# A change to a kernel

A Trainium2 kernel in raw Bass. Each change is traced through the code before it is run; then its result is given, and at the end why.

## The inputs

From the reference program:

~~~python
kernel_name = 'mk_pixart_seq_d4_seqx_r8_c75a26'
~~~

The reference program's inputs, by name, type and shape:

~~~text
x: float32 [16, 256, 128]
ctx_1024: float32 [16, 1601, 128]
cond_1024: float32 [16, 128]
L0_xcond_Wq: float32 [128, 128]
L0_xcond_bq: float32 [128]
L0_xcond_Wkv: float32 [128, 256]
L0_xcond_bkv: float32 [256]
L0_xcond_Wp: float32 [128, 128]
L0_xcond_bp: float32 [128]
L0_xcond_Wss_q: float32 [128, 256]
L0_xcond_bss_q: float32 [256]
L0_xcond_Wss_kv: float32 [128, 256]
L0_xcond_bss_kv: float32 [256]
L1_xcond_adaln_w: float32 [128, 768]
L1_xcond_adaln_b: float32 [768]
L1_xcond_qkv_w: float32 [128, 384]
L1_xcond_qkv_b: float32 [384]
L1_xcond_sa_proj_w: float32 [128, 128]
L1_xcond_sa_proj_b: float32 [128]
L1_xcond_q_w: float32 [128, 128]
L1_xcond_q_b: float32 [128]
L1_xcond_kv_w: float32 [128, 256]
L1_xcond_kv_b: float32 [256]
L1_xcond_ca_proj_w: float32 [128, 128]
L1_xcond_ca_proj_b: float32 [128]
L1_xcond_fc1_w: float32 [128, 512]
L1_xcond_fc1_b: float32 [512]
L1_xcond_fc2_w: float32 [512, 128]
L1_xcond_fc2_b: float32 [128]
L2_xcond_W_mod: float32 [128, 768]
L2_xcond_b_mod: float32 [768]
L2_xcond_W_qkv: float32 [128, 384]
L2_xcond_b_qkv: float32 [384]
L2_xcond_W_proj: float32 [128, 128]
L2_xcond_b_proj: float32 [128]
L2_xcond_W_qc: float32 [128, 128]
L2_xcond_b_qc: float32 [128]
L2_xcond_W_kvc: float32 [128, 256]
L2_xcond_b_kvc: float32 [256]
L2_xcond_W_cproj: float32 [128, 128]
L2_xcond_b_cproj: float32 [128]
L2_xcond_W_mlp1: float32 [128, 512]
L2_xcond_b_mlp1: float32 [512]
L2_xcond_W_mlp2: float32 [512, 128]
L2_xcond_b_mlp2: float32 [128]
L3_xcond_ln_gamma: float32 [128]
L3_xcond_ln_beta: float32 [128]
L3_xcond_Wq: float32 [128, 128]
L3_xcond_Wk: float32 [128, 128]
L3_xcond_Wv: float32 [128, 128]
L3_xcond_router_W: float32 [384, 3]
L3_xcond_router_b: float32 [3]
L3_xcond_e_w1: float32 [3, 384, 256]
L3_xcond_e_b1: float32 [3, 256]
L3_xcond_e_w2: float32 [3, 256, 128]
L3_xcond_e_b2: float32 [3, 128]
L3_xcond_gate_w1: float32 [384, 128]
L3_xcond_gate_b1: float32 [128]
L3_xcond_gate_w2: float32 [128, 128]
L3_xcond_gate_b2: float32 [128]
L3_xcond_out_w: float32 [128, 128]
L3_xcond_out_b: float32 [128]
~~~

## The kernel

This version passes the check below. Parts that the changes do not touch are left out, as marked.

~~~python
import numpy as np
import concourse.bass as bass
from concourse import mybir
from contextlib import ExitStack
B, N, D = 16, 256, 128
S = 1601
H, HD = 16, 8
EARLY = 3
G = 4
NG = H // G
NPAIR = NG // 2
STEP = 16
R9 = 9 * HD
MR = 96
NR = 16
# ... lines 16 to 19 left out
FULL = S // 128
LAST = S - FULL * 128
LN_EXP = "natural_log_exp_and_others"
CHUNKS = [(0, 401), (401, 400), (801, 400), (1201, 400)]
SPANS = [(0, 401), (400, 401), (800, 401), (1200, 401)]
CROSS_TILES = [128] * FULL + [LAST]
SELF_TILES = [128, 128]
M_L0 = dict(scq=0, shq=1, sck=2, shk=3)
M_L1 = dict(sh_a=4, sc_a=5, g_a=6, sh_m=7, sc_m=8, g_m=9)
M_L2 = dict(sh_a=10, sc_a=11, g_a=12, sh_m=13, sc_m=14, g_m=15)
NMOD = 16
MOD_SCALES = (0, 2, 5, 8, 11, 14)
# ... lines 32 to 39 stand in the diff
    main = [("mean", D), ("pick", 2 * G), ("ident", D), ("eps5", 1), ("eps6", 1), ("one", 1)]
    for a in ATT:
        main += [(a + "wq", D), (a + "wk", D), (a + "wv", D), (a + "wp", NPAIR * D), (a + "bv", NPAIR),
                 (a + "bq", 1), (a + "bk", 1), (a + "bp", 1)]
    for m in MLP:
# ... lines 45 to 58 left out
class Count:
    def __init__(self, start, per, batches):
        self.start, self.per, self.batches = dict(start), per, batches
    def at(self, name, b, k):
        return self.start.get(name, 0) + b * self.per[name] + k
    def after(self):
        return {n: self.start.get(n, 0) + self.batches * p for n, p in self.per.items()}
class Phase:
    def __init__(self, name, start, before):
        self.name, self.before = name, before
        self.cross = name in ("a0", "c1", "c2")
        self.raw = name == "c1"
        self.tiles = CROSS_TILES if self.cross else SELF_TILES
        self.nt = len(self.tiles)
        self.nk = sum(self.tiles)
        self.eps = "eps5" if name == "a0" else "eps6"
        self.mod = {"a0": (0, 1), "s1": (5, 4), "s2": (11, 10)}.get(name)
# ... lines 76 to 78 left out
        self.nm = G * len(SPANS) if self.cross else G // 2
        ctx = self.cross and not self.raw
        if self.cross:
            self.prep = ["mean", "square", "var", "norm", "q"]
            if ctx:
# ... lines 84 to 97 stand in the diff
            ctx_rstd=1 if ctx else 0, ctx_offset=1 if ctx else 0, ctx_normed=1 if ctx else 0,
            split_stored=16 + 16 * len(self.key_stores), stream_done=1 if self.gate is not None else 0,
            **{"packed_loaded%d" % g: 112 if self.cross else 64 for g in range(NG)}), B)
        self.shift_tile = self.nt - 2 if self.cross else self.nt - 1
    def after(self):
        return self.c.after()
    def maximum_at(self, slot):
        t, n = slot
        spread = max(n - 2, 1)
        return [j for j in range(self.nm) if min(j * spread // self.nm, n - 1) == t]
    def early(self, first, end):
# ... lines 109 to 115 stand in the diff
                at.update(v1=36, v2=40, v3=42)
# ... lines 117 to 123 stand in the diff
                          k0=4, k1=4, k2=5, k3=5, v0=6, v1=6, v2=7, v3=7)
        return [(at[n], "prep", n) for n in sorted(self.prep, key=lambda n: at[n])]
def head_rows():
    cross, own = [(h, h * S, (h + 1) * S) for h in range(1, G)], [(h, h * N, (h + 1) * N) for h in range(G)]
    return [[(2 * h + 2, c0, c1, 1.0) for h, c0, c1 in cross] + [(2, G * N, S, 1.0)] +
# ... lines 129 to 131 left out
class Element:
    def __init__(self, ph, b, prev, nxt, misc):
        self.ph, self.b, self.prev, self.nxt, self.misc = ph, b, prev, nxt, misc
        pieces = []
        if ph is None:
            if nxt:
                pieces += [(0, "prep", n) for n in nxt[0].prep]
            if prev:
                pieces += [(0, "post", n) for n in ("d", "e", "y")]
        else:
            if prev:
                at = dict(d=3, e=5, y=9) if ph.cross else dict(d=1, e=3, y=4)
                pieces += [(at[n], "post", n) for n in at]
            if nxt:
# ... lines 146 to 152 stand in the diff
    def group(self, g):
        return (self.ph, self.b, g) if g < NG else (*self.nxt, g - NG) if self.nxt else None
    def maxima(self, g, t):
        ahead, far, nt = self.group(g + 1), self.group(g + 2), self.ph.nt
        if not self.ph.cross or not ahead or not ahead[0].cross:
            return [(*ahead, j) for j in ahead[0].maximum_at((t, nt))] if ahead else []
        if t >= nt - EARLY:
            p = t - (nt - EARLY)
            return [(*far, j) for j in far[0].early(p, p + 1)] if far and far[0].cross else []
        return [(*ahead, j) for j in ahead[0].early(t + EARLY, t + EARLY + 1)]
    def maxima_behind(self, g, t):
        if self.ph.cross or g < NG - 1 or t < self.ph.nt - 1 or not self.nxt or not self.nxt[0].cross:
            return []
        return [(*self.nxt, 1, j) for j in self.nxt[0].early(0, EARLY)]
    def owner(self, role):
        return {"post": self.prev, "prep": self.nxt}[role]
    def use(self, role, name):
        return self.misc + self.uses.index((role, name))
    def here(self, slot):
        found = [(r, n) for s, r, n in self.pieces if s == slot]
        if found and found[0] in [("rows", "r%d" % g) for g in range(NG)]:
            return [], found
        return found[:1], found[1:]
def elements(ph, misc, chained, follows):
    last = B - 1
    out = {}
    out["before"] = None if chained else Element(None, None, None, (ph, 0), misc)
    misc += 0 if chained else len(out["before"].uses)
    out["first"] = Element(ph, 0, (chained, last) if chained else None, (ph, 1), misc)
    misc += len(out["first"].uses)
# ... lines 183 to 193 left out
        self.mod, self.gate = ((8, 7), 9) if name == "m1" else ((14, 13), 15)
# ... lines 195 to 199 left out
class LastPhase:
    def __init__(self, start):
# ... lines 202 to 207 left out
        nt = len(CROSS_TILES)
        one.update(l_max=2 * len(CHUNKS), l_maxed=2 * len(CHUNKS), l_scores=nt, l_probs=nt, l_pv=nt, l_acc=nt, l_pb=2,
                   l_pbc=2)
        self.c = Count({}, one, B)
        two = dict.fromkeys("""l_biases l_g2 l_tanh l_gate l_out l_delta l_stream""".split(), 1)
        two.update(l_hidden=7, l_silu=7, l_expert=3, l_w=3, l_routed=3)
        self.c2 = Count({}, two, B // 2)
        self.tail = dict(sum=1, spread=3, ev=5, logits=7, pb0=10, pb1=12)
        self.maxima = {4 + j: j for j in range(2 * len(CHUNKS))}
    def run(self, engine, loop, step, experts):
        step(0, 0, False, True)
        step(1, 1, True, True)
        with loop(engine, 1, B // 2 - 1) as i:
            step(i * 2, 0, True, True)
            experts(i + -1)
            step(i * 2 + 1, 1, True, True, i + -1)
        step(B - 2, 0, True, True)
        experts(B // 2 - 2)
        step(B - 1, 1, True, False, B // 2 - 2)
def build(nc, xT, ctxN, ctxT, wmod, wmain, w3, outT, phases):
# ... lines 228 to 230 left out
    start = dict(probs_full=3, pv_done=2, heads_copied=2)
# ... lines 232 to 234 left out
    for name in phases:
        before = plan[-1] if plan and isinstance(plan[-1], Phase) else None
        plan.append(Phase(name, start, before) if name in ATT else
                    MlpPhase(name, start) if name in MLP else LastPhase(start))
        if name != "l3":
            start = {**start, **plan[-1].after()}
    misc = 0
    for k, ph in enumerate(plan):
        if isinstance(ph, Phase):
# ... lines 244 to 263 stand in the diff
        return full_at.get((ph.before.name, B - 1, NG - 1)) if ph.before else None
    stream_total = {k: (ph.misc_after, ph.after().get("stream_done", 0) if not isinstance(ph, LastPhase) else 0)
                    for k, ph in enumerate(plan)}
    ctx = ExitStack()
    with ctx:
        def sb(name, shape, dt):
            return ctx.enter_context(nc.sbuf_tensor(name, shape, dt))
        sems = {}
        def sem(name):
            if name not in sems:
                sems[name] = ctx.enter_context(nc.semaphore(name))
            return sems[name]
        def wait(eng, name, n):
            if not (isinstance(n, int) and n <= 0):
                eng.wait_ge(sem(name), n)
# ... lines 279 to 281 left out
        KP = [sb("KP%d" % g, [128, G * S], bf16) for g in range(NG)]
        QP = [sb("QP%d" % g, [128, G * N], bf16) for g in range(NG)]
# ... lines 284 to 288 left out
        KSF = sb("KSF", [D, 3 * S + 1], bf16)
        KS = KSF[:, 0:3 * S].rearrange("p (r k) -> p r k", r=3)
        QS = sb("QS", [D, 3, N], bf16)
        REST = sb("REST", [D, N + S], f32)
# ... lines 293 to 318 left out
        MP = [ctx.enter_context(nc.psum_tensor("pair%d" % k, [128, 1024], f32)) for k in range(2)]
        OB, MISC = [ctx.enter_context(nc.psum_tensor("bank%d" % k, [128, 512], f32)) for k in (6, 7)]
        bank = SC + [MP[k][:, c:c + 512] for k in range(2) for c in (0, 512)] + [OB, MISC]
# ... lines 322 to 334 left out
        def wait_apart(eng, name, n):
            eng.wait_ge(sem(name), n)
            eng.sem_inc(sem("passed"), 1)
        def stream_ready(eng, ph):
            if ph is not None:
                wait(eng, "misc_free", ph.misc_after)
                wait(eng, "stream_done", ph.after().get("stream_done", 0))
        def before(ph):
# ... lines 343 to 380 left out
        def mlp_tensor(pe, ph):
            at = ph.c.at
            stream_ready(pe, before(ph))
            def mean(u):
                if u >= 2:
                    pe.wait_ge(sem("mlp_centered"), at("mlp_centered", u - 2, 1))
                nc.tensor.matmul(bank[u % 2][:, :], w("mean"), unit(X, u), start=True, stop=True).then_inc(
                    sem("mlp_mean"), 1)
            def var(u):
# ... lines 390 to 392 left out
                nc.tensor.matmul(bank[2 + u % 2][:, :], w("mean"), SQU[u % SETS], start=True, stop=True).then_inc(
# ... lines 394 to 413 left out
        def mlp_scalar(act, ph):
            at = ph.c.at
            def square(u):
# ... lines 417 to 438 left out
        def mlp_vector(dve, ph):
            at = ph.c.at
            def center(u):
# ... lines 442 to 444 left out
                nc.vector.tensor_tensor(XCU[u % SETS], unit(X, u), bank[u % 2][:, :], ALU.subtract).then_inc(
                    sem("mlp_centered"), 1)
            def norm(u):
# ... lines 448 to 476 left out
        def last_sync(sp, ph):
            at, at2 = ph.c.at, ph.c2.at
            def load(b, r):
                sp.dma_start(CTX_T[r][:, 0:S], ctxT[ds(b, 1)].rearrange("o d s -> (o d) s")).then_inc(
# ... lines 481 to 485 left out
            def store(i):
                sp.wait_ge(sem("l_stream"), at2("l_stream", i, 1))
                sp.dma_start(outT[:, ds(i * 2 * N, 2 * N)], X[:, ds(i * 2 * N, 2 * N)]).then_inc(
# ... lines 489 to 493 left out
            for r in range(2):
                sp.wait_ge(sem("l_pv"), at("l_pv", r, len(CROSS_TILES)))
                load(2 + r, r)
            with loop(sp, 1, B // 2 - 1) as i:
                for r in range(2):
                    sp.wait_ge(sem("l_pv"), at("l_pv", i * 2 + r, len(CROSS_TILES)))
# ... lines 500 to 503 left out
            sp.wait_ge(sem("out_stored"), 16 * (B // 2))
        def last_tensor(pe, ph):
# ... lines 506 to 517 left out
            def mean(u):
                if u >= 2:
                    pe.wait_ge(sem("l_centered"), at0("l_centered", u - 2, 1))
                nc.tensor.matmul(bank[u % 2][:, :], w("mean"), unit(X, u), start=True, stop=True).then_inc(
                    sem("l_mean"), 1)
            def project(u, name, need, free, first, lhsT, rhs):
# ... lines 524 to 526 left out
                nc.tensor.matmul(bank[first + u % 2][:, :], lhsT, rhs, start=True, stop=True).then_inc(sem(name), 1)
# ... lines 528 to 537 left out
            def maximum(b, r, j):
                if j == 0:
                    pe.wait_ge(sem("l_query"), at("l_query", b, 1))
                    pe.wait_ge(sem("l_ctxT%d" % r), (b - r) * 8 + 16)
                    wait(pe, "l_rowed", at("l_rowed", b, 0))
                else:
                    wait(pe, "l_maxed", at("l_maxed", b, j - len(MB) + 1))
# ... lines 545 to 547 left out
            def rows(b, r):
# ... lines 549 to 553 left out
            def tail(b, r, t):
                if t == ph.tail["sum"]:
                    pe.wait_ge(sem("l_acc"), at("l_acc", b, len(CROSS_TILES)))
                    wait(pe, "l_pbc", at("l_pbc", b, 0))
# ... lines 558 to 593 left out
            def step(b, r, prev, ahead, done=None):
                kn, kT = CTX_N[r], CTX_T[r]
                if done is not None:
                    pe.wait_ge(sem("l_w"), at2("l_w", done, 3))
                for t in range(len(CROSS_TILES) + 1):
# ... lines 599 to 601 left out
                    if t < len(CROSS_TILES):
                        kt, v = CROSS_TILES[t], r * len(CROSS_TILES) + t
                        wait(pe, "l_probs", at("l_probs", b, t - 1))
# ... lines 605 to 608 left out
                    if t:
                        kt, v = CROSS_TILES[t - 1], r * len(CROSS_TILES) + t - 1
                        if t == 1:
                            wait(pe, "l_heads", at("l_heads", b, 0))
# ... lines 613 to 617 left out
                    if ahead and t in ph.maxima:
                        if done is not None and ph.maxima[t] == 0:
                            pe.wait_ge(sem("l_tanh"), at2("l_tanh", done, 1))
                        if done is not None and ph.maxima[t] == 1:
                            pe.wait_ge(sem("l_delta"), at2("l_delta", done, 1))
# ... lines 623 to 656 left out
        def last_scalar(act, ph):
# ... lines 658 to 678 left out
            def tail(b, r, t):
                half = slice(r * N, (r + 1) * N)
# ... lines 681 to 689 left out
            def step(b, r, prev, ahead, done=None):
                for t, kt in enumerate(CROSS_TILES):
                    v = r * len(CROSS_TILES) + t
                    wait(act, "l_pv", at("l_pv", b, t - 1))
                    wait(act, "l_acc", at("l_acc", b, t - 1))
# ... lines 695 to 698 left out
                wait(act, "l_weighed", at("l_weighed", b, 0))
# ... lines 700 to 721 left out
        def last_vector(dve, ph):
# ... lines 723 to 739 left out
            def norms():
                for u in range(B // 2 + 4):
                    if u < B // 2:
# ... lines 743 to 745 left out
                        nc.vector.tensor_tensor(XCU[u % SETS], unit(X, u), bank[u % 2][:, :], ALU.subtract).then_inc(
# ... lines 747 to 765 left out
            def maximum(b, r, j):
                qt, c = j // len(CHUNKS), j % len(CHUNKS)
                after_b(b, "l_max", j + 1)
                nc.vector.tensor_reduce(MX[:, qt, c:c + 1], MB[j % 3][:, 0:CHUNKS[c][1]], AX.X, ALU.max).then_inc(
                    sem("l_maxed"), 1)
            def shifts(b, r):
# ... lines 772 to 777 left out
                nc.vector.tensor_tensor(NMB[r][:, 0:2, 1], NMF[:, 0:2], NMB[r][:, 0:2, 0], ALU.subtract).then_inc(
                    sem("l_shift_low"), 1)
            def tail(b, r, t):
# ... lines 781 to 790 left out
                elif t == ph.tail["logits"]:
# ... lines 792 to 800 left out
                    nc.vector.tensor_tensor(LT[:, 1, :].rearrange("p (t e) -> p t e", e=E3),
                                            LT[:, 0, :].rearrange("p (t e) -> p t e", e=E3),
                                            LT[:, 3, 0:2].unsqueeze(2).to_broadcast([128, 2, E3]),
                                            ALU.subtract).then_inc(sem("l_lsub"), 1)
# ... lines 805 to 815 left out
            def step(b, r, prev, ahead, done=None):
# ... lines 817 to 873 left out
        def _(sp):
            sp.dma_start(WM[:, :], wmod).then_inc(sem("wmod_loaded"), 16)
            first = COLS["s1wq"][0]
            sp.dma_start(W[:, 0:first], wmain[:, 0:first]).then_inc(sem("weights_loaded"), 16)
            sp.dma_start(X[:, 0:2 * N], xT[:, 0:2 * N]).then_inc(sem("x_loaded"), 16)
            def load_context(el, used):
                ph, b = el.nxt
                wait(sp, "misc_full", used)
                if ph.raw:
                    sp.dma_start(CT[:, 0:S], ctxT[ds(b, 1)].rearrange("o d s -> (o d) s")).then_inc(
                        sem("ctx_loaded"), 16)
                else:
                    sp.dma_start(CN[:, 0:FULL, :], ctxN[ds(b, 1), 0:FULL * 128, :].rearrange(
                        "o (p t) d -> (o p) t d", t=FULL)).then_inc(sem("ctx_loaded"), 16)
                    sp.dma_start(CN[0:LAST, FULL, :], ctxN[ds(b, 1), FULL * 128:S, :].rearrange(
                        "o p d -> (o p) d")).then_inc(sem("ctx_loaded"), 16)
            prepared = []
            def prepare(el, then=None):
                ph, b = el.nxt
                at = ph.c.at
                prepared.append(el)
                if ph.cross and (len(prepared) == 1 or not prepared[-2].nxt[0].cross):
                    load_context(el, el.misc)
                if el is plan[0].el["before"]:
                    sp.dma_start(X[:, 2 * N:B * N], xT[:, 2 * N:B * N]).then_inc(sem("rest_loaded"), 16)
                    sp.dma_start(W[:, first:NW], wmain[:, first:NW]).then_inc(sem("rest_loaded"), 16)
                for g in range(NG):
                    wait(sp, "packed_loaded%d" % g, at("packed_loaded%d" % g, b, 0))
                sp.wait_ge(sem("low_done"), at("low_done", b, 1))
# ... lines 903 to 909 stand in the diff
                for g in range(NG):
                    if then and then.nxt[0] is ph and g == (NG - 1 if ph.raw else NG - 2):
                        load_context(then, el.use("prep", "v3" if ph.raw else "t3") + 1)
                    if el.ph is None:
                        sp.wait_ge(sem("packs_set"), 2)
                        stream_ready(sp, before(ph))
                    else:
                        sp.wait_ge(sem("scores_full"), el.ph.c.at("scores_full", el.b, 2 * el.ph.nt * (g + 1)))
                    heads = 1 if ph.cross else G
                    for h in range(0, G, heads):
                        sp.dma_start(KP[g][0:R9, h * ph.nk:(h + heads) * ph.nk],
                                     kscr[:, G * g + h:G * g + h + heads, :].rearrange("r h k -> r (h k)").unsqueeze(
                                         1).to_broadcast([3 * HD, 3, heads * ph.nk])).then_inc(
                            sem("packed_loaded%d" % g), 16)
                    for r in range(3):
                        sp.dma_start(QP[g][24 * r:24 * r + 24, :],
                                     scr_q[:, :, G * g:G * g + G, :].rearrange("a d h q -> d a (h q)")).then_inc(
                            sem("packed_loaded%d" % g), 16)
            sp.wait_ge(sem("cleared"), 1)
            every = []
            for ph in plan:
                if isinstance(ph, Phase):
                    every += [ph.el["before"]] if ph.el["before"] else []
                    every += [ph.el["first"]] + [ph.el["middle"](i) for i in range(1, B - 1)]
                    every += [ph.el["last"]] if ph.el["last"].nxt else []
            for ph in plan:
                if isinstance(ph, Phase):
                    for el in every:
                        if el.ph is ph or el is ph.el["before"]:
                            k = every.index(el)
                            then = every[k + 1] if k + 1 < len(every) else None
                            prepare(el, then if then and then.nxt[0].cross else None)
                    if ph.name == "c2" and "l3" in phases:
                        stream_ready(sp, ph)
                        sp.dma_start(W3A, w3[:, 0:SPLIT3]).then_inc(sem("last_weights"), 16)
                        sp.dma_start(W3B, w3[:, SPLIT3:NW3]).then_inc(sem("last_weights"), 16)
                elif isinstance(ph, LastPhase):
                    last_sync(sp, ph)
            if not isinstance(plan[-1], LastPhase):
                stream_ready(sp, plan[-1])
                sp.dma_start(outT, X[:, :]).then_inc(sem("out_stored"), 16)
                sp.wait_ge(sem("out_stored"), 16)
        @block.tensor
        def _(pe):
# ... lines 954 to 969 left out
            def row_products(ph, g, out):
                c = 8 if ph.cross else 0
                for qt in range(2):
                    last = nc.tensor.matmul(out[MR:MR + NR, qt * 128:(qt + 1) * 128], NMB[g % 2][:, qt, c:c + NR],
                                            IDB[:, :], start=True, stop=True)
                return last
            def piece(el, role, name, cols=128):
                if name in NO_BANK:
                    return
                use = el.use(role, name)
                wait(pe, "misc_free", use)
                if role == "rows":
                    ph, b, g = el.group(int(name[1]) + 1)
                    pe.wait_ge(sem("shift_ready"), ph.c.at("shift_ready", b, g + 1))
                    row_products(ph, g, MISC).then_inc(sem("misc_full"), 1)
# ... lines 985 to 987 left out
                if name == "mean":
                    if ph.before and ph.before.gate is not None:
                        pe.wait_ge(sem("stream_done"), ph.before.c.at("stream_done", b, 1))
                    last = strips_of(cols, MISC[:, 0:N], w("mean"), xcols(b))
                elif name == "var":
                    pe.wait_ge(sem("squared"), at("squared", b, 1))
                    last = strips_of(cols, MISC[:, 0:N], w("mean"), SQ[:, 0:N])
                elif name == "q":
                    done = "normed" if ph.mod else "unit_done"
                    pe.wait_ge(sem(done), at(done, b, 1))
# ... lines 998 to 1000 left out
                elif name[0] == "t":
                    j = int(name[1])
                    pe.wait_ge(sem("ctx_normed"), at("ctx_normed", b, 1))
                    for k, t in enumerate(range(4 * j, min(4 * j + 4, ph.nt))):
                        last = nc.tensor.transpose(MISC[:, k * 128:(k + 1) * 128], CN[:, t, :], w("ident"))
                elif name[0] == "k":
                    c0, n = CHUNKS[int(name[1])]
# ... lines 1008 to 1010 left out
                elif name[0] == "v":
                    src = CT if ph.cross else XM
                    for k, t in enumerate(range(4 * int(name[1]), min(4 * int(name[1]) + 4, ph.nt))):
                        kt = ph.tiles[t]
                        last = strips_of(cols, MISC[0:kt, k * D:(k + 1) * D], src[:, t * 128:t * 128 + kt], w(ph.name + "wv"))
                elif name == "d":
# ... lines 1017 to 1019 left out
                elif name == "e":
# ... lines 1021 to 1023 left out
                elif name == "y":
                    for p in range(NPAIR):
                        last = strips_of(cols, MISC[:, 0:N], w(ph.name + "wp", p * D, D), ON[:, p * N:(p + 1) * N],
                                         start=(p == 0), stop=(p == NPAIR - 1))
                last.then_inc(sem("misc_full"), 1)
# ... lines 1029 to 1035 stand in the diff
                    c0 = h * ph.nk + t * 128
                    last = strips_of(cols, SC[half][0:kt, k * N:(k + 1) * N], KP[g][:, c0:c0 + kt],
                                     QP[g][:, h * N:(h + 1) * N])
                last.then_inc(sem("scores_full"), 1)
            def maximum(ph, b, g, j, cols=128):
                at = ph.c.at
# ... lines 1042 to 1048 stand in the diff
                        h, qt, (c0, n) = j // 4, j // 2 % 2, SPANS[j % 2 * 2 + k]
                        last = strips_of(cols, MP[j % 2][:, k * 512:k * 512 + n],
                                         QP[g][0:MR, h * N + qt * 128:h * N + qt * 128 + 128],
                                         KP[g][0:MR, h * ph.nk + c0:h * ph.nk + c0 + n])
                    else:
                        h = 2 * j + k
                        for qt in range(2):
                            last = strips_of(cols, MP[j % 2][:, (2 * qt + k) * N:(2 * qt + k + 1) * N],
                                             QP[g][0:MR, h * N + qt * 128:h * N + qt * 128 + 128],
                                             KP[g][0:MR, h * ph.nk:(h + 1) * ph.nk])
# ... lines 1059 to 1065 stand in the diff
                    pe.wait_ge(sem("values_packed"), at("values_packed", b, g + 1))
                    if g % 2 == 0:
                        pe.wait_ge(sem("heads_copied"), at("heads_copied", b, g // 2))
                pe.wait_ge(sem("probs_full"), at("probs_full", b, 2 * (g * ph.nt + t + 1)))
                for h in range(G):
                    last = nc.tensor.matmul(OB[32 * h:32 * h + STEP + HD + 1, 0:N], VA[g % 2][0:kt, t, h, :],
                                            P[(g * ph.nt + t) % 2][0:kt, h * N:(h + 1) * N],
                                            start=(g % 2 == 0 and t == 0), stop=(g % 2 == 1 and t == ph.nt - 1))
                last.then_inc(sem("pv_done"), 1)
            def element(el):
                ph, b = el.ph, el.b
                last_tile = (el.prev[0], el.prev[1], NG - 1, el.prev[0].nt - 1) if el.prev else None
                for g in range(NG):
                    ahead = el.group(g + 1)
                    for t in range(ph.nt):
# ... lines 1081 to 1089 stand in the diff
                        for piece_ in among:
                            piece(el, *piece_, first if piece_[1] in SHORT else 128)
                        scores(ph, b, g, t, 1, first)
                        for j in js[third:2 * third]:
                            maximum(*j, first)
# ... lines 1095 to 1097 left out
                        for j in js[2 * third:]:
                            maximum(*j, then)
                        if ahead and not ph.cross and t == ph.shift_tile:
                            shift_rows(*ahead)
                        for piece_ in behind:
                            piece(el, *piece_, then if piece_[1] in SHORT else 128)
                        for j in el.maxima_behind(g, t):
                            maximum(*j)
            for ph in plan:
                if isinstance(ph, Phase):
                    if ph.el["before"]:
                        stream_ready(pe, before(ph))
                        for piece_ in sum(ph.el["before"].here(0), []):
                            piece(ph.el["before"], *piece_)
                        pe.wait_ge(sem("packs_set"), 2)
# ... lines 1113 to 1139 left out
        def _(act):
# ... lines 1141 to 1145 left out
            def piece(el, role, name):
                if role == "rows":
                    return
                ph, b = el.owner(role)
                at = ph.c.at
                use = None if name in NO_BANK else el.use(role, name)
                if name == "square":
                    act.wait_ge(sem("misc_free"), el.use(role, "mean") + 1)
                    nc.scalar.activation(SQ[:, 0:N], XC[:, 0:N], ACT.Square).then_inc(sem("squared"), 1)
                elif name == "var":
                    act.wait_ge(sem("misc_full"), use + 1)
                    nc.scalar.activation(LG[:, 0:N], MISC[:, 0:N], ACT.Ln, bias=w(ph.eps)).then_inc(sem("misc_free"), 1)
                    act.wait_ge(sem("misc_free"), use + 1)
                    nc.scalar.activation(RSTD[:, 0:N], LG[:, 0:N], ACT.Exp, scale=-0.5).then_inc(sem("rstd_done"), 1)
                elif name == "ctx_scale":
                    if ph.name == "a0":
                        act.wait_ge(sem("stats_done"), at("stats_done", b, 1))
                    nc.scalar.activation(CL[:, :], MV[:, b, :, 1], ACT.Ln, bias=w(ph.eps)).then_inc(sem("ctx_log"), 1)
                    act.wait_ge(sem("ctx_log"), at("ctx_log", b, 1))
                    nc.scalar.activation(CR[:, :], CL[:, :], ACT.Exp, scale=-0.5).then_inc(sem("ctx_rstd"), 1)
                elif name == "q" or name[0] == "k":
# ... lines 1167 to 1172 stand in the diff
                    else:
                        c0, n = CHUNKS[int(name[1])]
                        units = [("bk", 0, N + c0, n)]
                    for bias, c, r, n in units:
                        last = nc.scalar.activation(REST[:, r:r + n], MISC[:, c:c + n], ACT.Identity,
                                                    bias=w(ph.name + bias))
                    last.then_inc(sem("misc_free"), 1)
                elif name[0] == "t":
                    j = int(name[1])
                    n = 128 * min(4, ph.nt - 4 * j)
                    act.wait_ge(sem("misc_full"), use + 1)
# ... lines 1184 to 1186 left out
                    else:
                        last = nc.scalar.copy(CT[:, 512 * j:512 * j + n], MISC[:, 0:n])
                    last.then_inc(sem("misc_free"), 1)
                elif name[0] == "v":
                    j = int(name[1])
                    t0, n = 4 * j, min(4, ph.nt - 4 * j)
                    kt = ph.tiles[t0]
                    act.wait_ge(sem("misc_full"), use + 1)
                    if j == 0:
                        wait(act, "values_packed", at("values_packed", b, 0))
# ... lines 1197 to 1202 stand in the diff
                if half == 0:
                    act.wait_ge(sem("pv_done"), at("pv_done", b, v - 1))
                nc.scalar.activation(P[v % 2][0:kt, half * 2 * N:(half + 1) * 2 * N], SC[half][0:kt, :], ACT.Exp,
                                     scale=SCALE).then_inc(sem("probs_full"), 1)
            def copy_heads(ph, b, p):
                act.wait_ge(sem("pv_done"), ph.c.at("pv_done", b, (2 * p + 2) * ph.nt))
                nc.scalar.copy(RS[:, p * N:(p + 1) * N], OB[:, 0:N]).then_inc(sem("heads_copied"), 1)
            def element(el):
                ph, b = el.ph, el.b
                for g in range(NG):
                    for t in range(ph.nt):
                        among, behind = el.here(g * ph.nt + t)
                        exponentials(ph, b, g, t, 0)
                        for piece_ in among:
                            piece(el, *piece_)
                        exponentials(ph, b, g, t, 1)
                        if t == 0 and g == 2:
                            if el.prev:
                                act.wait_ge(sem("misc_free"), el.use("post", "e") + 1)
# ... lines 1222 to 1227 stand in the diff
                if isinstance(ph, Phase):
# ... lines 1229 to 1234 stand in the diff
                    element(ph.el["last"])
                    if ph.el["after"]:
                        copy_heads(ph, B - 1, 1)
                elif isinstance(ph, MlpPhase):
                    mlp_scalar(act, ph)
# ... lines 1240 to 1242 left out
        def _(dve):
# ... lines 1244 to 1264 left out
            for k, step in enumerate(head_rows()):
                dve.wait_ge(sem("keys_cleared"), k + 1)
                for g in range(2):
                    for rows, c0, c1, value in step:
                        last = nc.vector.memset(KP[g][MR:MR + rows, c0:c1], value)
                last.then_inc(sem("keys_cleared"), 1)
            dve.wait_ge(sem("keys_cleared"), 4)
            dve.sem_inc(sem("packs_set"), 1)
# ... lines 1273 to 1275 left out
            nc.vector.tensor_tensor(MODT[:, :].rearrange("p (k b) -> p k b", b=B),
                                    MISC[:, 0:NMOD * B].rearrange("p (k b) -> p k b", b=B),
                                    WM[:, NMOD * D:NMOD * (D + 1)].unsqueeze(2).to_broadcast([D, NMOD, B]),
# ... lines 1279 to 1282 left out
            last.then_inc(sem("mod_done"), 1)
            dve.wait_ge(sem("mod_done"), 1)
            dve.wait_ge(sem("x_loaded"), 16)
            def spread_rows(g):
                nc.vector.tensor_copy(QP[g][MR:MR + NR, N:G * N].rearrange("p (h q) -> p h q", q=N),
# ... lines 1288 to 1298 stand in the diff
                    dve.wait_ge(sem("misc_full"), use + 1)
                    nc.vector.tensor_copy(QP[g][MR:MR + NR, 0:N], MISC[MR:MR + NR, 0:N]).then_inc(sem("misc_free"), 1)
                    dve.wait_ge(sem("misc_free"), use + 1)
                    spread_rows(g)
                    return
                ph, b = el.owner(role)
                at = ph.c.at
                use = None if name in NO_BANK else el.use(role, name)
                if name == "mean":
                    dve.wait_ge(sem("misc_full"), use + 1)
                    nc.vector.tensor_tensor(XC[:, 0:N], xcols(b), MISC[:, 0:N], ALU.subtract).then_inc(
                        sem("misc_free"), 1)
                elif name == "norm":
                    dve.wait_ge(sem("rstd_done"), at("rstd_done", b, 1))
                    dst = XN if ph.mod else XM
                    nc.vector.tensor_tensor(dst[:, 0:N], XC[:, 0:N], RSTD[:, 0:N], ALU.mult).then_inc(
                        sem("unit_done"), 1)
                    if ph.mod:
# ... lines 1317 to 1322 stand in the diff
                        dve.wait_ge(sem("ctx_loaded"), at("ctx_loaded", b, 32))
                    nc.vector.bn_stats(ST[:, t, :], CN[:, t, :]).then_inc(sem("stats_read"), 1)
                    for done in range(max(t - 1, 0), t + 1 if t == FULL else t):
                        wait_apart(dve, "stats_read", at("stats_read", b, done + 1))
                        last = nc.vector.bn_aggr(MV[:, b, done, :], ST[:, done, :])
                        if done == FULL:
                            last.then_inc(sem("stats_done"), 1)
                elif name == "ctx_norm":
                    dve.wait_ge(sem("ctx_rstd"), at("ctx_rstd", b, 1))
                    dve.wait_ge(sem("ctx_loaded"), at("ctx_loaded", b, 32))
                    if ph.kvmod:
                        nc.vector.tensor_scalar(KVM[:, :].unsqueeze(2),
# ... lines 1335 to 1339 left out
                elif name == "d":
                    dve.wait_ge(sem("misc_full"), use + 1)
                    nc.vector.reciprocal(RDN[:, :], MISC[:, 0:2 * H]).then_inc(sem("misc_free"), 1)
                    dve.wait_ge(sem("misc_free"), use + 1)
                    nc.vector.tensor_scalar(RDX[:, :].rearrange("p (h r) -> p h r", r=STEP),
                                            RDN[:, :].unsqueeze(2).to_broadcast([128, 2 * H, STEP]), 1.0, None,
                                            ALU.mult).then_inc(sem("inverse_ready"), 1)
                elif name == "e":
                    dve.wait_ge(sem("misc_full"), use + 1)
                    nc.vector.tensor_tensor(ON[:, :], RS[:, :], MISC[:, :], ALU.mult).then_inc(sem("misc_free"), 1)
                elif name == "y":
                    bias = BPT[:, ph.layer:ph.layer + 1]
                    dve.wait_ge(sem("misc_full"), use + 1)
                    if ph.gate is None:
                        nc.vector.scalar_tensor_tensor(out=xcols(b), in0=MISC[:, 0:N], scalar=bias,
                                                       in1=xcols(b), op0=ALU.add, op1=ALU.add).then_inc(
                            sem("misc_free"), 1)
                    else:
                        nc.vector.tensor_scalar(XU[:, :], MISC[:, 0:N], bias, modcol(ph.gate, b),
                                                ALU.add, ALU.mult).then_inc(sem("misc_free"), 1)
                        dve.wait_ge(sem("misc_free"), use + 1)
# ... lines 1361 to 1374 left out
            def shifts(ph, b, g):
# ... lines 1376 to 1382 left out
                nc.vector.tensor_tensor(NMD[g % 2][:, :, :, 1], NMF[:, :].rearrange("p (q h) -> p q h", q=2),
                                        NMD[g % 2][:, :, :, 0], ALU.subtract).then_inc(sem("shift_ready"), 1)
# ... lines 1385 to 1407 left out
            for ph in plan:
                if isinstance(ph, Phase):
                    if ph.el["before"]:
# ... lines 1411 to 1415 left out
                        dve.wait_ge(sem("packs_set"), 2)
# ... lines 1417 to 1433 left out
                elif isinstance(ph, MlpPhase):
# ... lines 1435 to 1438 left out
        def _(pool):
            for g in range(NG):
                last = nc.gpsimd.memset(QP[g][:, :], 0.0)
# ... lines 1442 to 1445 left out
            for k, step in enumerate(head_rows()):
                for g in range(2, NG):
                    for rows, c0, c1, value in step:
                        last = nc.gpsimd.memset(KP[g][MR:MR + rows, c0:c1], value)
                last.then_inc(sem("ones_set"), 1)
                pool.wait_ge(sem("ones_set"), k + 1)
            pool.sem_inc(sem("packs_set"), 1)
            pool.wait_ge(sem("cleared"), 1)
            def piece(el, role, name):
                if role != "prep":
# ... lines 1456 to 1458 left out
                if name == "ctx_norm":
                    wait_apart(pool, "ctx_offset", at("ctx_offset", b, 1))
                    for t in range(ph.nt):
                        last = nc.gpsimd.tensor_scalar(CN[:, t, :], CN[:, t, :], CR[:, t:t + 1], CO[:, t:t + 1],
                                                       ALU.mult, ALU.add)
# ... lines 1464 to 1471 stand in the diff
                    first = 0 if name == "q" else 1 + int(name[1])
                    if name == "q":
                        wait(pool, "split_stored", at("split_stored", b, 0))
                    pool.wait_ge(sem("misc_free"), el.use(role, name) + 1)
                    for k, (dst, c, n, r) in enumerate(units):
                        rest = REST[:, r:r + n]
                        nc.gpsimd.tensor_copy(dst[:, 0, c:c + n], rest).then_inc(sem("high_done"), 1)
                        wait_apart(pool, "high_done", at("high_done", b, first + k + 1))
                        nc.gpsimd.tensor_tensor(rest, rest, dst[:, 0, c:c + n], ALU.subtract).then_inc(
                            sem("rest_done"), 1)
                        wait_apart(pool, "rest_done", at("rest_done", b, first + k + 1))
                        nc.gpsimd.tensor_copy(dst[:, 1, c:c + n], rest).then_inc(sem("mid_done"), 1)
                        pool.wait_ge(sem("mid_done"), at("mid_done", b, first + k + 1))
                        nc.gpsimd.tensor_tensor(dst[:, 2, c:c + n], rest, dst[:, 1, c:c + n],
                                                ALU.subtract).then_inc(sem("low_done"), 1)
            def pack_values(prev, ph, b, g, el):
                at = ph.c.at
                if g == 0:
                    pool.wait_ge(sem("misc_free"), el.use("prep", "v3" if ph.cross else "v0") + 1)
                if g >= 2:
                    wait_apart(pool, "pv_done", at("pv_done", b, (g - 1) * ph.nt))
                elif prev:
                    wait_apart(pool, "pv_done", prev[0].c.at("pv_done", prev[1], (g + 3) * prev[0].nt))
                else:
                    stream_ready(pool, before(ph))
                nc.gpsimd.tensor_copy(
                    VA[g % 2][:, 0:ph.nt, :, STEP * (g % 2):STEP * (g % 2) + HD],
                    VN[:, 0:ph.nt, G * HD * g:G * HD * (g + 1)].rearrange("p t (h d) -> p t h d", d=HD)).then_inc(
# ... lines 1500 to 1587 left out
~~~

## The check

Each version is built for the chip and then run in the instruction-level simulator with its race detector on. The run must end, and the outputs must be finite and agree with the reference within bounds. A version can fail by a data race, a semaphore race, a deadlock, NaN or inf, wrong values, a read of memory that it has not written, or a refusal by the build. The simulator fills memory that was never written with NaN and refuses most reads of bytes that still belong to an earlier tile.

## Change 1, to the kernel above

~~~diff
--- before.py
+++ after.py
@@ -32,8 +32,8 @@
 ATT = ["a0", "s1", "c1", "s2", "c2"]
 MLP = ["m1", "m2"]
 STATS = ["stats%d" % t for t in range(FULL + 1)]
-SHORT = ["mean", "var", "q", "k0", "k1", "k2", "k3", "d", "e", "y"]
-NO_BANK = ["square", "norm", "ctx_scale", "ctx_norm"] + STATS
+SHORT = ["mean", "var", "q", "k0", "k1", "k2", "k3", "v0", "v1", "v2", "v3", "d", "e", "y"]
+NO_BANK = ["square", "norm", "part", "ctx_scale", "ctx_norm"] + STATS
 PHASES = ("a0", "s1", "c1", "m1", "s2", "c2", "m2", "l3")
 def _columns():
     cols, at = {}, 0
@@ -84,14 +84,14 @@
                 self.prep += (STATS if name == "a0" else []) + ["ctx_scale", "ctx_norm", "t0", "t1", "t2", "t3"]
             self.prep += ["k0", "k1", "k2", "k3", "v0", "v1", "v2", "v3"]
         else:
-            self.prep = ["mean", "square", "var", "norm", "q", "v0"]
-        units = 5 if self.cross else 2
-        self.key_stores = [(3, 0, CHUNKS[2][0]), (5, CHUNKS[2][0], S - CHUNKS[2][0])] if self.cross else [(2, 0, N)]
+            self.prep = ["mean", "square", "var", "norm", "q", "part", "v0"]
+        units = 5 if self.cross else 1
+        self.key_stores = [(3, 0, CHUNKS[2][0]), (5, CHUNKS[2][0], S - CHUNKS[2][0])] if self.cross else [(0, 0, N)]
         self.c = Count(start, dict(
             scores_full=2 * self.nt * NG, probs_full=2 * self.nt * NG, pv_done=self.nt * NG,
             heads_copied=NPAIR, inverse_ready=1, max_full=self.nm * NG, max_done=self.nm * NG,
             shift_step=2 * NG, shift_ready=NG, values_packed=NG,
-            squared=1, rstd_done=1, unit_done=1, normed=1 if self.mod else 0,
+            key_step=0 if self.cross else 4, squared=1, rstd_done=1, unit_done=1, normed=1 if self.mod else 0,
             high_done=units, rest_done=units, mid_done=units, low_done=units,
             ctx_loaded=0 if not self.cross else (16 if self.raw else 32),
             stats_done=1 if name == "a0" else 0, stats_read=FULL + 1 if name == "a0" else 0, ctx_log=1 if ctx else 0,
@@ -109,7 +109,7 @@
         return [j for j in range(self.nm) if first <= j * self.nt // self.nm < end]
     def prep_slots(self, host):
         if host.cross:
-            at = dict(mean=0, square=1, var=2, norm=2, q=6, v0=34)
+            at = dict(mean=0, square=1, var=2, norm=2, q=6, part=7, v0=34)
             if self.cross:
                 at.update({n: j * 8 // 13 for j, n in enumerate(STATS)})
                 at.update(ctx_scale=8, ctx_norm=8, t0=14, t1=15, k0=16, k1=18, t2=19, t3=20, k2=21, k3=23)
@@ -117,7 +117,7 @@
                 if self.raw:
                     at.update(k0=10, k1=15, k2=17, k3=19)
         else:
-            at = dict(mean=0, square=0, var=1, norm=1, q=2, v0=5)
+            at = dict(mean=0, square=0, var=1, norm=1, q=2, part=2, v0=5)
             if self.cross:
                 at.update({n: 1 for n in STATS})
                 at.update(ctx_scale=1, ctx_norm=2, t0=3, t1=3, t2=3, t3=3,
@@ -146,7 +146,7 @@
                 pieces += nxt[0].prep_slots(ph)
             if ph.cross:
                 for g in range(NG if nxt else NG - 1):
-                    pieces.append((g * ph.nt + ph.nt - 2, "rows", "r%d" % g))
+                    pieces.append((g * ph.nt + ph.nt - 3, "rows", "r%d" % g))
         self.pieces = sorted(pieces, key=lambda x: x[0])
         self.uses = [(role, n) for _, role, n in self.pieces if n not in NO_BANK]
         self.slots = 1 if ph is None else ph.nt * NG
@@ -244,20 +244,16 @@
             follows = plan[k + 1] if k + 1 < len(plan) and isinstance(plan[k + 1], Phase) else None
             ph.el, misc = elements(ph, misc, ph.before, follows)
         ph.misc_after = misc
-    rows_at, full_at, done, full = {}, {}, 0, 0
+    rows_at, full_at = {}, {}
     for ph in plan:
         if isinstance(ph, Phase):
             if ph.el["before"]:
-                rows_at[ph.name, 0, 0], full_at[ph.name, 0, 0] = done, full
-                done, full = done + 1, full + 1
+                full_at[ph.name, 0, 0] = len(full_at)
             for el in [ph.el["first"]] + [ph.el["middle"](i) for i in range(1, B - 1)] + [ph.el["last"]]:
                 for g in range(NG if el.nxt else NG - 1):
                     t_ph, t_b, t_g = el.group(g + 1)
-                    rows_at[t_ph.name, t_b, t_g] = done
-                    done += 1
-                    if not ph.cross:
-                        full_at[t_ph.name, t_b, t_g] = full
-                        full += 1
+                    table = rows_at if ph.cross else full_at
+                    table[t_ph.name, t_b, t_g] = len(table)
     def rows_before(ph, b, g):
         if g or b:
             return full_at.get((ph.name, b, g - 1) if g else (ph.name, b - 1, NG - 1))
@@ -903,7 +899,10 @@
                 sp.dma_start(scr_q.rearrange("a d h q -> (d h) a q"), QS[:, :, :]).then_inc(sem("split_stored"), 16)
                 kscr = scr_k if ph.cross else scr_ks
                 for made, k0, n in ph.key_stores:
-                    sp.wait_ge(sem("low_done"), at("low_done", b, made))
+                    if ph.cross:
+                        sp.wait_ge(sem("low_done"), at("low_done", b, made))
+                    else:
+                        sp.wait_ge(sem("key_step"), at("key_step", b, 4))
                     sp.dma_start(kscr[:, :, k0:k0 + n].rearrange("(r d) h k -> (d h) r k", r=3),
                                  KS[:, :, k0:k0 + n]).then_inc(sem("split_stored"), 16)
                 sp.wait_ge(sem("split_stored"), at("split_stored", b, ph.c.per["split_stored"]))
@@ -1029,7 +1028,10 @@
             def scores(ph, b, g, t, half, cols):
                 at, kt = ph.c.at, ph.tiles[t]
                 if t == 0:
-                    pe.wait_ge(sem("rows_done"), rows_at[ph.name, b, g] + 1)
+                    if (ph.name, b, g) in full_at:
+                        pe.wait_ge(sem("rows_upper" if half else "rows_lower"), full_at[ph.name, b, g] + 1)
+                    else:
+                        pe.wait_ge(sem("rows_done"), rows_at[ph.name, b, g] + 1)
                 pe.wait_ge(sem("probs_full"), at("probs_full", b, 2 * (g * ph.nt + t) + half - 1))
                 for k in range(2):
                     h = 2 * half + k
@@ -1042,7 +1044,8 @@
                 if j == 0:
                     pe.wait_ge(sem("packed_loaded%d" % g), at("packed_loaded%d" % g, b, ph.c.per["packed_loaded%d" % g]))
                 elif j == 1 and rows_before(ph, b, g) is not None:
-                    pe.wait_ge(sem("rows_copied"), rows_before(ph, b, g) + 1)
+                    pe.wait_ge(sem("rows_lower"), rows_before(ph, b, g) + 1)
+                    pe.wait_ge(sem("rows_upper"), rows_before(ph, b, g) + 1)
                 wait(pe, "max_done", at("max_done", b, g * ph.nm + j - 1))
                 for k in range(2):
                     if ph.cross:
@@ -1059,7 +1062,8 @@
                 last.then_inc(sem("max_full"), 1)
             def shift_rows(ph, b, g):
                 pe.wait_ge(sem("shift_ready"), ph.c.at("shift_ready", b, g + 1))
-                row_products(ph, g, MP[1]).then_inc(sem("rows_full"), 1)
+                for half in range(2):
+                    row_products(ph, g, MP[1][:, half * 512:(half + 1) * 512]).then_inc(sem("rows_full"), 1)
             def head_values(ph, b, g, t):
                 at, kt = ph.c.at, ph.tiles[t]
                 if t == 0:
@@ -1081,9 +1085,7 @@
                         js = el.maxima(g, t)
                         third = -(-len(js) // 3)
                         among, behind = el.here(g * ph.nt + t)
-                        first, then = 128, 128
-                        if ph.cross:
-                            first, then = 32, 32
+                        first, then = 32, 32
                         scores(ph, b, g, t, 0, first)
                         for j in js[:third]:
                             maximum(*j, first)
@@ -1167,6 +1169,7 @@
                     act.wait_ge(sem("misc_full"), use + 1)
                     if name == "q":
                         wait(act, "low_done", at("low_done", b, 0))
+                        wait(act, "key_step", at("key_step", b, 0))
                         units = [("bq", 0, 0, N)]
                         if not ph.cross:
                             units.append(("bk", N, N, N))
@@ -1197,6 +1200,11 @@
                     nc.scalar.copy(VN[0:kt, t0:t0 + n, :],
                                    MISC[0:kt, 0:n * D].rearrange("p (t d) -> p t d", d=D)).then_inc(
                         sem("misc_free"), 1)
+            def copy_rows(ph, b, g):
+                act.wait_ge(sem("rows_full"), 2 * full_at[ph.name, b, g] + 1)
+                nc.scalar.copy(QP[g][MR:MR + NR, 0:2 * N].rearrange("p (h q) -> p h q", q=N),
+                               MP[1][MR:MR + NR, 0:N].unsqueeze(1).to_broadcast([NR, 2, N])).then_inc(
+                    sem("rows_lower"), 1)
             def exponentials(ph, b, g, t, half):
                 at, kt, v = ph.c.at, ph.tiles[t], g * ph.nt + t
                 act.wait_ge(sem("scores_full"), at("scores_full", b, 2 * v + half + 1))
@@ -1222,6 +1230,8 @@
                             copy_heads(ph, b, 0)
                         elif t == 0 and g == 0 and el.prev:
                             copy_heads(*el.prev, 1)
+                        if el.group(g + 1) and not ph.cross and t == ph.shift_tile:
+                            copy_rows(*el.group(g + 1))
                         for piece_ in behind:
                             piece(el, *piece_)
             for ph in plan:
@@ -1229,6 +1239,9 @@
                     if ph.el["before"]:
                         for piece_ in sum(ph.el["before"].here(0), []):
                             piece(ph.el["before"], *piece_)
+                    if ph.el["before"]:
+                        act.wait_ge(sem("packs_set"), 2)
+                        copy_rows(ph, 0, 0)
                     element(ph.el["first"])
                     for i in range(1, B - 1):
                         element(ph.el["middle"](i))
@@ -1288,11 +1301,10 @@
                                       QP[g][MR:MR + NR, 0:N].unsqueeze(1).to_broadcast([NR, G - 1, N])).then_inc(
                     sem("rows_done"), 1)
             def copy_rows(ph, b, g):
-                full = full_at[ph.name, b, g]
-                dve.wait_ge(sem("rows_full"), full + 1)
-                nc.vector.tensor_copy(QP[g][MR:MR + NR, 0:N], MP[1][MR:MR + NR, 0:N]).then_inc(sem("rows_copied"), 1)
-                dve.wait_ge(sem("rows_copied"), full + 1)
-                spread_rows(g)
+                dve.wait_ge(sem("rows_full"), 2 * full_at[ph.name, b, g] + 2)
+                nc.vector.tensor_copy(QP[g][MR:MR + NR, 2 * N:4 * N].rearrange("p (h q) -> p h q", q=N),
+                                      MP[1][MR:MR + NR, 512:512 + N].unsqueeze(1).to_broadcast([NR, 2, N])).then_inc(
+                    sem("rows_upper"), 1)
             def piece(el, role, name):
                 if role == "rows":
                     use, g = el.use(role, name), el.group(int(name[1]) + 1)[2]
@@ -1317,6 +1329,18 @@
                         dve.wait_ge(sem("unit_done"), at("unit_done", b, 1))
                         nc.vector.tensor_scalar(XM[:, 0:N], XN[:, 0:N], modcol(ph.mod[0], b), modcol(ph.mod[1], b),
                                                 ALU.mult, ALU.add).then_inc(sem("normed"), 1)
+                elif name == "part":
+                    rest, step = REST[:, N:2 * N], at("key_step", b, 0)
+                    wait(dve, "split_stored", at("split_stored", b, 0))
+                    dve.wait_ge(sem("misc_free"), el.use(role, "q") + 1)
+                    nc.vector.tensor_copy(KS[:, 0, 0:N], rest).then_inc(sem("key_step"), 1)
+                    wait_apart(dve, "key_step", step + 1)
+                    nc.vector.tensor_tensor(rest, rest, KS[:, 0, 0:N], ALU.subtract).then_inc(sem("key_step"), 1)
+                    wait_apart(dve, "key_step", step + 2)
+                    nc.vector.tensor_copy(KS[:, 1, 0:N], rest).then_inc(sem("key_step"), 1)
+                    wait_apart(dve, "key_step", step + 3)
+                    nc.vector.tensor_tensor(KS[:, 2, 0:N], rest, KS[:, 1, 0:N], ALU.subtract).then_inc(
+                        sem("key_step"), 1)
                 elif name[:5] == "stats":
                     t = int(name[5:])
                     if t == 0:
@@ -1464,8 +1488,6 @@
                     last.then_inc(sem("ctx_normed"), 1)
                 elif name == "q" or name[0] == "k":
                     units = [(QS, 0, N, 0)] if name == "q" else []
-                    if name == "q" and not ph.cross:
-                        units.append((KS, 0, N, N))
                     if name[0] == "k":
                         c0, n = CHUNKS[int(name[1])]
                         units.append((KS, c0, n, N + c0))
~~~

### Trace

1. Hunks, in order.
- `SHORT` gains v0..v3; `NO_BANK` gains "part".
- Self `prep` gains "part"; `units` 2→1; `key_stores` (0,0,N); new count `key_step`, 4 per self batch.
- Slots: part=7 in a cross host, part=2 in a self host.
- The "rows" piece moves from slot nt-2 to nt-3.
- `rows_at` holds cross-hosted groups; `full_at` holds "before" and self-hosted groups.
- SP waits `key_step` 4 before the self key store.
- `scores` waits `rows_lower`/`rows_upper` or `rows_done`; `maximum` j==1 waits both new semaphores.
- `shift_rows` writes both halves of `MP[1]`, two `rows_full` increments.
- `first, then = 32, 32` for self phases too.
- ACT "q" waits `key_step`; new ACT `copy_rows` (QP cols 0:2N from `MP[1][:, 0:N]`) with two call sites.
- DVE `copy_rows` writes QP cols 2N:4N from `MP[1][:, 512:768]`; new DVE "part" splits REST into KS; Pool loses its KS unit.

2. Row counts. For a0, `full_at[a0,0,0]=0`. PE raises `rows_full` to 1 and 2; ACT waits 2·0+1, DVE 2·0+2. All later a0 groups, and (s1,0,0), are in `rows_at`, raised only by `spread_rows` in the "rows" piece. s1 element 0 gives (s1,0,1..3),(s1,1,0) entries 1..4; ACT waits 3,5,7,9 and DVE 4,6,8,10. The last s1 element gives (c1,0,0) entry 64, copied by ACT through `el.group(4)`. c2 last: no nxt, three rows pieces, three `rows_at` entries. Each new semaphore has one incrementing engine. Counts agree.

3. `MP[1]` banks. It is [128,1024] fp32, two banks. The Trainium skill, PSUM page, states that two engines on one bank × quadrant collide, reads included, and that different banks are clean. ACT reads the first bank while PE writes or DVE reads the second. `out[MR:MR+NR, qt*128:...]` uses columns 0:256 of each 512 slice, which the two copies read. Does `shift_rows` overwrite maxima not yet reduced? Self j=1 fills all 1024 columns of `MP[1]`; the wait on `shift_ready` g+1 precedes both halves. The DVE lines between reduce and `shifts` are left out. The next writer of `MP[1]` is `maximum` j==1, which waits both `rows_lower` and `rows_upper` at `rows_before+1`. With cols=32 the 32-wide strips are the form cross phases use; `strips_of` is left out.

4. DVE `copy_rows` and QP. PE `maximum` reads rows 0:96, the copies write rows 96:112, the DMA writes 0:72. Earlier PE reads of rows 96:112 of `QP[g]` (previous batch scores) precede `shift_rows` on PE, and matmuls complete in program order per the TensorE page; `rows_full` sits on that matmul. Half 0 reads heads 0,1 (cols 0:512, ACT) and waits `rows_lower`; half 1 reads cols 512:1024 and waits `rows_upper`. The initial Pool memset is covered on ACT by `act.wait_ge(sem("packs_set"), 2)`. Does s1 group 1 overwrite rows that DVE `spread_rows` wrote earlier? That write was consumed by PE scores behind `rows_done`, then `rows_full`. Ordered transitively.

5. ACT order in a self element, t=1. ACT: exp half 0, among, exp half 1, `copy_rows`, behind. `copy_rows` needs PE `shift_rows(*ahead)`, which comes before PE's behind pieces and needs DVE `shifts`. PE up to there needs `misc_free` only for among pieces, which ACT handles before. In the "before" path `copy_rows(a0,0,0)` follows all prep pieces; PE's maxima need `packed_loaded`, which needs those pieces. No cycle on ACT.

6. "part" placement. Self host, slot 2 holds q then part (stable sort by prep order): among=[q], behind=[part]. PE returns on `NO_BANK`; ACT matches no branch ("p"); Pool matches neither test. Cross host: slot 7 for s1 prep holds only part; q at 6. DVE waits `misc_free` use(q)+1, raised by ACT's last activation, which writes `REST[:, N:2N]`. ACT's queue is strict FIFO. Could DVE block PE? At slot 2 (g=1,t=0) PE issues q among, before its behind pieces; ACT q needs `low_done` and `key_step` of batch b-1, raised one element earlier. DVE's maxima reduces of that slot sit in left-out lines; PE's q precedes the later maxima and needs only `normed` (slot 1). No cycle seen.

7. KS and REST hazards. DVE writes KS after `split_stored` at(b,0), so the previous DMA read is done; for s1 b=0 that total includes a0's last stores. The four ops chain through `wait_apart` at step+1..3. SP waits `key_step` at(b,4): s1 b=0 gives 4, b=15 gives 64; s2 starts at 64 because cross adds 0 and `start` carries. SP also still waits `low_done` at(b,1) for QS; with units=1 Pool raises one per batch. ACT q of the next batch rewrites `REST[:, N:2N]` only after `key_step` at(b,0). For c1 b=0 that value is 64, and c1's k pieces come later on ACT. Pool's KS writes for c1 follow its q piece, which waits `split_stored`. For s2 b=0, DVE's in-place REST write follows ACT q, which waited `low_done` of c1. Closed. DVE mixed fp32/bf16 operands all start at partition 0.

8. Rows piece moved to slots 10, 23, 36, 49. Slot 23 meets k3=23 in a0 and slot 36 meets v1=36. `pieces` appends prep before rows, so found[0] is prep: among=[k3], behind=[rows r1]. Rows stays behind, as with the special case. All engines share the `uses` order. Does `shift_ready` exist by t=10? Cross maxima: nm=16, nt=13; `early(t+3,t+4)` with j·13//16: j=15 gives 12, so t=9. The last maximum is issued at t=9, before the rows piece at t=10. For a self ahead (g=3, next s1), `maximum_at((t,13))`: spread 11, j=1 at t=5. PE side is in time. DVE must run `shifts` before its rows piece at t=10, since PE waits `shift_ready` and DVE waits `misc_full`. `self.shift_tile = self.nt - 2` = 11 for cross, the same value as the old rows slot. If the DVE element calls `shifts` at `t == ph.shift_tile`, then DVE at t=10 waits `misc_full` for the rows use, PE waits `shift_ready`, and DVE reaches `shifts` only at t=11: a cycle. The only printed use of `shift_tile` is guarded by `not ph.cross`; DVE lines 1385 to 1407, which place `shifts`, are left out. The printed lines do not decide it. The old order had slack: maxima ended at t=9, and rows at 11.

9. Rows at t=10 write `QP[g+1]` rows 96:112, last read by scores of the previous batch, earlier on PE; `misc_full` orders it. Old removed wait `rows_copied` went with the removed spread; no reader remains in printed code.

10. Weighing. No printed line yields a race, count mismatch or illegal operand. The open risk is the step 8 cycle, decided by unseen lines; the cross value of `shift_tile` is unused in printed code, which keeps the suspicion alive. On printed lines, the riskiest new access is ACT's read of `MP[1][MR:MR+NR, 0:N]` beside PE and DVE, closed by separate banks and the `rows_lower`/`rows_upper` waits in `maximum`. The forecast is a pass, with deadlock as the main alternative.

Verdict before the run: it passes the check (chance of passing: 62 in 100).

### Result

The version passed the check.

## Why change 1 passed

A near version failed with a data race:

~~~text
PsumBankConflict: PSUM bank conflict (core 0): Activation READ(pair1) and the earlier DVE READ(pair1) both use PSUM bank 4, partitions 96-127, and nothing orders them: the earlier instruction is DVE instruction #105 and engine Activation is only synchronized with DVE instructions through #104.
Prior Instruction I-128991 : DVE TensorCopy wait:S[rows_full]>=1 out=[dt.bfloat16@QP0_set+98816:[[1024, 16], [1, 512]]] in=[dt.float32@pair1_set+98304:[[1024, 16], [0, 2], [1, 256]]]  update:S[rows_upper]++1
[cut]
~~~

From that version to this one:

~~~diff
--- before.py
+++ after.py
@@ -1063,5 +1063,6 @@
             def shift_rows(ph, b, g):
                 pe.wait_ge(sem("shift_ready"), ph.c.at("shift_ready", b, g + 1))
-                row_products(ph, g, MP[1]).then_inc(sem("rows_full"), 1)
+                for half in range(2):
+                    row_products(ph, g, MP[1][:, half * 512:(half + 1) * 512]).then_inc(sem("rows_full"), 1)
             def head_values(ph, b, g, t):
                 at, kt = ph.c.at, ph.tiles[t]
@@ -1201,5 +1202,5 @@
                         sem("misc_free"), 1)
             def copy_rows(ph, b, g):
-                act.wait_ge(sem("rows_full"), full_at[ph.name, b, g] + 1)
+                act.wait_ge(sem("rows_full"), 2 * full_at[ph.name, b, g] + 1)
                 nc.scalar.copy(QP[g][MR:MR + NR, 0:2 * N].rearrange("p (h q) -> p h q", q=N),
                                MP[1][MR:MR + NR, 0:N].unsqueeze(1).to_broadcast([NR, 2, N])).then_inc(
@@ -1301,7 +1302,7 @@
                     sem("rows_done"), 1)
             def copy_rows(ph, b, g):
-                dve.wait_ge(sem("rows_full"), full_at[ph.name, b, g] + 1)
+                dve.wait_ge(sem("rows_full"), 2 * full_at[ph.name, b, g] + 2)
                 nc.vector.tensor_copy(QP[g][MR:MR + NR, 2 * N:4 * N].rearrange("p (h q) -> p h q", q=N),
-                                      MP[1][MR:MR + NR, 0:N].unsqueeze(1).to_broadcast([NR, 2, N])).then_inc(
+                                      MP[1][MR:MR + NR, 512:512 + N].unsqueeze(1).to_broadcast([NR, 2, N])).then_inc(
                     sem("rows_upper"), 1)
             def piece(el, role, name):
~~~

The riskiest place is the split of `copy_rows` between ScalarE and VectorE, two PSUM readers with no semaphore between them. The deciding rule is on the Trainium skill's PSUM page: two engines on one bank × quadrant collide, reads against reads included, while different banks run clean. The message applies the same rule.

In the near version both copies read `MP[1][MR:MR + NR, 0:N]` behind one `rows_full` value. That is `pair1`, bank 4; rows 96:112 lie in quadrant 96-127. I-128991 waits `rows_full>=1` and reads `pair1_set+98304` (96·1024, column 0). The Activation read is synchronized only through DVE #104, not #105.

This version has `shift_rows` write the rows twice, once per 512-column half, each with its own increment. DVE reads `MP[1][MR:MR + NR, 512:512 + N]`, bank 5, after `2 * full_at + 2`; ScalarE reads bank 4 after `2 * full_at + 1`. ScalarE's read may overlap the second matmul pair or the DVE read, both in bank 5. `maximum` at j == 1 waits `rows_lower` and `rows_upper` before rewriting either bank. The earlier kernel had one printed reader of those rows, DVE, then `spread_rows` in SBUF. Chip behaviour: not run.

The trace in hindsight. The forecast was right. Step 3 decided it: separate banks for the two readers, plus both waits in `maximum`.

False words:
- Step 5, "which ACT handles before": the among pieces d and e are read and freed by DVE.
- Step 6, "needs only `normed`": PE's q also runs `wait(pe, "misc_free", use)`.
- Step 8, "only printed use of `shift_tile`": there are two, on PE and on ACT, both behind `not ph.cross`.

Steps 3, 6 and 8 rested partly on left-out lines (`strips_of`, the DVE element). The result settles step 8's doubt: the rows piece at slot nt-3 gave no deadlock in the simulator.

To carry over. When a PSUM evacuation is split between ScalarE and VectorE, compute the bank and 32-partition quadrant of each read; they must differ or be ordered by a semaphore, even though both only read. Then check that the next matmul into those banks waits for both readers.
